# A change to a kernel

A Trainium2 kernel in raw Bass. Each change is traced through the code before it is run; then its result is given, and at the end why.

## The inputs

From the reference program:

~~~python
kernel_name = 'mk_decoder_postln_d4_seqx_r8_a9c818'
~~~

The reference program's inputs, by name, type and shape:

~~~text
x: float32 [16, 64, 128]
ctx_1024: float32 [16, 64, 128]
mask_BxSx1_ff1: float32 [16, 64, 1]
mask_BxS2_bk0: bool [16, 64]
mask_SxS2_bk1: bool [64, 64]
mask_Bx1xSxS2_ik1: int32 [16, 1, 64, 64]
L0_attn_Wq_w: float32 [128, 128]
L0_attn_Wq_b: float32 [128]
L0_attn_Wk_w: float32 [128, 128]
L0_attn_Wk_b: float32 [128]
L0_attn_Wv_w: float32 [128, 128]
L0_attn_Wv_b: float32 [128]
L0_attn_Wo_w: float32 [128, 128]
L0_attn_Wo_b: float32 [128]
L0_attn_Ww_w: float32 [16, 128]
L0_attn_Ww_b: float32 [16]
L0_attn_Wr_w: float32 [16, 128]
L0_attn_Wr_b: float32 [16]
L0_xattn_WQ: float32 [128, 128]
L0_xattn_bQ: float32 [128]
L0_xattn_WK: float32 [128, 128]
L0_xattn_bK: float32 [128]
L0_xattn_WV: float32 [128, 128]
L0_xattn_bV: float32 [128]
L0_xattn_WO: float32 [128, 128]
L0_xattn_bO: float32 [128]
L0_ffn_wqkv: float32 [2, 128, 1536]
L0_ffn_q_scale: float32 [2, 64]
L0_ffn_k_scale: float32 [2, 64]
L0_ffn_wo: float32 [2, 512, 128]
L0_ffn_ln_g: float32 [2, 128]
L0_ffn_ln_b: float32 [2, 128]
L0_ffn_w1: float32 [2, 128, 682]
L0_ffn_b1: float32 [2, 682]
L0_ffn_w2: float32 [2, 341, 128]
L0_ffn_b2: float32 [2, 128]
L1_attn_W_qkv: float32 [384, 128]
L1_xattn_Wq: float32 [128, 128]
L1_xattn_bq: float32 [128]
L1_xattn_Wk: float32 [128, 128]
L1_xattn_bk: float32 [128]
L1_xattn_Wv: float32 [128, 128]
L1_xattn_bv: float32 [128]
L1_xattn_Wo: float32 [128, 128]
L1_xattn_bo: float32 [128]
L1_ffn_scores: float32 [512, 8]
L1_ffn_expert_weights: float32 [512, 2]
L1_ffn_top_experts: int32 [512, 2]
L1_ffn_w1: float32 [128, 1024]
L1_ffn_w2: float32 [1024, 128]
L2_attn_W_in: float32 [128, 128]
L2_attn_b_in: float32 [128]
L2_attn_W_out: float32 [128, 128]
L2_attn_b_out: float32 [128]
L2_attn_decay: float32 []
L2_attn_mix: float32 []
L2_xattn_Wqkv: float32 [128, 384]
L2_xattn_bqkv: float32 [384]
L2_xattn_Wo: float32 [128, 128]
L2_xattn_bo: float32 [128]
L2_ffn_w_router: float32 [16, 128]
L2_ffn_gate_up_proj: float32 [16, 128, 512]
L2_ffn_down_proj: float32 [16, 256, 128]
L2_ffn_w_gate: float32 [256, 128]
L2_ffn_w_up: float32 [256, 128]
L2_ffn_w_down: float32 [128, 256]
L3_attn_W_q: float32 [128, 128]
L3_attn_W_k: float32 [128, 128]
L3_attn_W_v: float32 [128, 128]
L3_attn_W_o: float32 [128, 128]
L3_attn_b_o: float32 [128]
L3_attn_rel_emb: float32 [511, 8]
L3_xattn_Wq: float32 [128, 128]
L3_xattn_Wk: float32 [128, 128]
L3_xattn_Wv: float32 [128, 128]
L3_xattn_Wo: float32 [128, 128]
L3_ffn_Wg: float32 [8, 128]
L3_ffn_W1: float32 [8, 128, 512]
L3_ffn_b1: float32 [8, 512]
L3_ffn_W2: float32 [8, 512, 128]
L3_ffn_b2: float32 [8, 128]
~~~

## The kernel

This version passes the check below. Parts that the changes do not touch are left out, as marked.

~~~python
from contextlib import ExitStack
import numpy as np
import concourse.bass as bass
from concourse import mybir
ALU = mybir.AluOpType
ACT = mybir.ActivationFunctionType
F32 = mybir.dt.float32
I32 = mybir.dt.int32
U8 = mybir.dt.uint8
BF16 = mybir.dt.bfloat16
AX = mybir.AxisListType
P = 128
B, S = 16, 64
TOK = B * S
HALF = TOK // 2
NB = HALF // S
NT = HALF // P
MT = 2 * NT
MB = 2 * NB
# ... lines 20 to 22 left out
BIG = 3e38
NE2, NF2 = 16, 256
NE3, NF3 = 8, 512
# ... lines 26 to 45 left out
    at, n = {}, 0
    for name, w in names:
        at[name] = (n, w)
# ... lines 49 to 52 left out
        self.count = {}
    def __call__(self, sem, n=1):
        self.count[id(sem)] = self.count.get(id(sem), 0) + n
        return self.count[id(sem)]
    def now(self, sem):
        return self.count.get(id(sem), 0)
def lagged(steps, n):
    for i in range(n + len(steps)):
        for lag, step in enumerate(steps):
# ... lines 62 to 97 left out
LOCAL_TABLE = {"act.rn": "exp", "act.ex": "exp", "act.ug": "gelu"}
AFTER_PE, AFTER, SAME = 0.35, 0.2, 0.05
def local_plan():
    rows, queue = {}, {}
# ... lines 102 to 109 left out
    at, end, free, held, table = {q: 0 for q in queue}, {}, {}, {}, None
# ... lines 111 to 113 left out
        for step, ns in queue.items():
# ... lines 115 to 131 left out
        rank, start, n, step = min(picks, key=lambda p: p[1])
        engine, name = step.split(".")
# ... lines 134 to 136 left out
        table = LOCAL_TABLE.get(step, table)
# ... lines 138 to 157 left out
CHAIN_HALVES = ("dve.sc", "pool.ce", "act.ex", "pe.tu", "act.pt")
CHAIN_TABLE = {"act.ex": "exp", "act.up": "gelu"}
# ... lines 160 to 162 left out
    rows = []
    if name in ATT:
        src = [] if name[0] == "x" else ["x"]
# ... lines 166 to 218 left out
def chain_plan(stages):
# ... lines 220 to 224 left out
        for x2 in (0, 1) if step in ("pe.v", "pe.va") else (None,):
# ... lines 226 to 238 left out
        engine, what = step.split(".")
# ... lines 240 to 246 left out
    at, end, free, held, table = {q: 0 for q in queue}, {}, {}, {}, None
    out = {"pe": [], "act": [], "dve": [], "pool": [], "dma": []}
    for _ in jobs:
# ... lines 250 to 269 left out
        key, engine = queue[q][at[q]], q[0:q.index(".")]
# ... lines 271 to 273 left out
        table = CHAIN_TABLE.get(q, table)
# ... lines 275 to 287 left out
BLOCKS = (TOK + NE2 * (P - 1)) // P
BATCHES = [(0, 4), (4, 16), (16, BLOCKS)]
# ... lines 290 to 295 stand in the diff
    eat, ewidth = columns(EARLY)
    n_first = sum(n for _, n in FIRST)
# ... lines 298 to 305 stand in the diff
            return ctx.enter_context(nc.sbuf_tensor(name, shape, dt))
        def sem(name):
            return ctx.enter_context(nc.semaphore(name))
# ... lines 309 to 312 left out
        X = sb("X", [P, MT, P])
        X1 = sb("X1", [P, MT, P])
        XB_id = sb("XB_id", [P, MT, P + 1])
        XB = XB_id[:, :, 0:P]
        XT = sb("XT", [P, TOK])
        HT = sb("HT", [P, MB, S])
        CT = sb("CT", [P, TOK])
        Q = sb("Q", [P, 2 * VS_WIDE, 2, S])
        VX = sb("VX", [P, VS_WIDE, 16, 9])
        VX32 = sb("VX32", [P, VS_NARROW, 32, 5])
        sm = sb("sm", [P, 4, 512])
        mx = sb("mx", [P, 4, 8])
        pr = sb("pr", [P, 2, 8, 2, S])
# ... lines 326 to 328 left out
        OB = sb("OB", [P, 4, P])
        WO = sb("WO", [P, 4, 2, 2, P])
# ... lines 331 to 355 left out
        G = sb("G", [P, 4, HALF])
        col = sb("col", [P, 8, MT])
        QM = sb("QM", [P, 4, 2, 2, S])
        PM = sb("PM", [P, 4, 2, P])
        rn = sb("rn", [P, MT, 16])
        next_token = sb("next_token", [P, P])
        zero = sb("zero", [P, P])
        ones = sb("ones", [P, P])
        tri = sb("tri", [P, P])
        newrow = sb("newrow", [P, NE2, MT])
        steps24 = sb("steps24", [P, BLOCKS + 1])
        full8 = sb("full8", [P, MT])
        slot = sb("slot", [P, MT], I32)
        owner = sb("owner", [P, BLOCKS + 1], I32)
        whose = sb("whose", [P, BLOCKS + 1])
        token_of = sb("token_of", [P, BLOCKS])
        upward = sb("upward", [P, 1])
        blk = sb("blk", [P, 3, NE3])
# ... lines 374 to 379 stand in the diff
        def early_w(name, a=0, b=None):
            o, n = eat[name]
# ... lines 382 to 391 left out
        lg, one, two, tmp, sig, gate = (
# ... lines 393 to 396 left out
        before = PM[:, :, :, :].rearrange("p a b q -> p (a b q)")[:, 0:(BLOCKS + 1) * NE2].rearrange("p (j e) -> p j e", e=NE2)
        shared = [YF[:, :], HT[:, :, :].rearrange("p b k -> p (b k)")]
        XG = [pr[:, i // 8, i % 8, :, :].rearrange("p b k -> p (b k)") for i in range(16)] + [
# ... lines 400 to 402 left out
        YB = [pT[:, i // 8, i % 8, :] for i in range(16)] + [G[:, 2 + i // 4, (i % 4) * P:(i % 4 + 1) * P]
# ... lines 404 to 426 left out
            Q[:, :, :, :].rearrange("p a c q -> p (a c q)")[:, i * WIDE2:(i + 1) * WIDE2] for i in range(2)]
        e2_w = room(0, NE2 * WIDE2, "p (e n) -> p e n", e=NE2)
# ... lines 429 to 435 stand in the diff
        bank = [ctx.enter_context(nc.psum_tensor(f"bank{i}", [P, 512], F32)) for i in range(8)]
        first_in, rest_in, masks_in, f0_in, f1_in, g_in, e2_in, e3_in, wo_in = (sem(n) for n in (
            "first_in", "rest_in", "masks_in", "f0_in", "f1_in", "g_in", "e2_in", "e3_in", "wo_in"))
# ... lines 439 to 441 left out
        dve_link, act_link, pool_link = sem("dve_link"), sem("act_link"), sem("pool_link")
        pool_init, init_dve, mixed_ready, mixed_full, quad_ready, masked = (sem(n) for n in (
# ... lines 444 to 451 left out
        q_split, k_copied, k_split, exped, pt_ready, o_ready, xt_ready, ht_ready, inner_ready, rel_ready = (sem(n) for n in (
# ... lines 453 to 474 left out
        logit_full, choice_full, rank_full, gate_mid, up_mid, xe_full, block_full = (sem(n) for n in (
            "logit_full", "choice_full", "rank_full", "gate_mid", "up_mid", "xe_full", "block_full"))
        score_ready, choice_ready, silu_ready, xe_ready, first_staged, xs_ready = (sem(n) for n in (
            "score_ready", "choice_ready", "silu_ready", "xe_ready", "first_staged", "xs_ready"))
        lg_ready, one_ready, slot_ready, mid_ready, block_ready = (sem(n) for n in (
# ... lines 480 to 485 stand in the diff
        att = {
            "x0": dict(i=0, heads=16, scale=P ** -0.5, mask=0, ctx=True),
# ... lines 488 to 496 left out
        def tile(ap, t):
            return ap[:, t * P:(t + 1) * P]
# ... lines 499 to 510 left out
        def bc(ap, shape, dim):
            return ap.unsqueeze(dim).to_broadcast(shape)
# ... lines 513 to 520 left out
        def _(sp):
# ... lines 522 to 533 left out
            def output_weights(name):
                d, o = P // att[name]["heads"], at[f"{name}.o"][0]
                for c in range(2):
                    own = small[:, o:o + P].rearrange("(h c d) n -> c h d n", c=2, d=d)[c]
                    for b in range(2):
                        sp.dma_start(WO[b * S:(b + 1) * S, att[name]["i"] % 4, b, c, :], own).then_inc(wo_in, 16)
# ... lines 540 to 543 left out
            sp.wait_ge(ot_stored, 8)
            sp.dma_start(big[:, 0:a1], early[:, 0:a1]).then_inc(f0_in, 16)
            sp.dma_start(big[:, a1:a2], early[:, a1:a2]).then_inc(f1_in, 16)
# ... lines 547 to 556 stand in the diff
            for e in range(0, NE2, 4):
                sp.dma_start(e2_w[:, e:e + 4, 0:2 * NF2], gup[e:e + 4].rearrange("e p n -> p e n")).then_inc(e2_in, 16)
                for c in range(2):
                    sp.dma_start(e2_w[:, e:e + 4, 2 * NF2 + c * P:2 * NF2 + (c + 1) * P],
                                 down[e:e + 4, c * P:(c + 1) * P, :].rearrange("e p n -> p e n")).then_inc(e2_in, 16)
            def slots_in(slots, blocks):
                for i, (a, b) in enumerate(BATCHES):
                    rows = pr[:, :, :, :, :].rearrange("p z i b k -> p (z i) (b k)")
                    home = rows[:, a:b, :] if b <= 16 else sm[:, 0:2, :].rearrange("p z (i n) -> p (z i) n", n=P)[:, a - 16:b - 16, :]
                    sp.dma_start(home, slots[a * P:b * P, 0:P].rearrange("(i p) n -> p i n", p=P)).then_inc(xg_in[min(i, 1)], 16)
                sp.dma_start(token_of[:, 0:blocks].unsqueeze(2), slots[:, P:P + 1].rearrange("(i p) n -> p i n", p=P),
                             allow_slow_non_contiguous=True).then_inc(token_in, 16)
# ... lines 569 to 589 left out
            sp.wait_ge(block_full, BLOCKS)
            for e in range(0, NE3, 4):
                sp.dma_start(e3_w[:, e:e + 4, 0:NF3], e3w1[e:e + 4].rearrange("e p n -> p e n")).then_inc(e3_in, 16)
# ... lines 593 to 604 stand in the diff
                if t % 2:
                    sp.wait_ge(restored, 2 * MT + t // 2 + 1)
                else:
                    sp.wait_ge(x_ready, LAST_NORM - MT + t // 2 + 1)
                sp.dma_start(out[:, t:t + 1, :], X[:, t:t + 1, :]).then_inc(out_sent, 16)
            sp.wait_ge(out_sent, 16 * MT)
        @block.tensor
        def _(pe):
            due = Tally()
            hold = {}
            def fill(b, used_by):
                if b in hold:
                    pe.wait_ge(*hold[b])
                hold[b] = (used_by, due(used_by))
                return bank[b]
            mm = pe.matmul
            ident = w("ident")
# ... lines 622 to 658 left out
            def chain(part):
                at_ = {("x", t): f1_at[t] for t in f1_at if part == 1}
                for step, name, u, t, s_, h in planned[part]["pe"]:
# ... lines 662 to 749 left out
                    if step == "fo":
                        pe.wait_ge(on_ready, at_["on", t])
                        pe.transpose(fill(BK["fo"], o_ready)[:, 0:P], OB[:, t % 4, :], ident).then_inc(folded, 1)
                        at_["o", t] = due.now(o_ready)
                    if step == "y" and a:
# ... lines 755 to 757 left out
                        for b in range(2):
                            for c in range(2):
                                last = mm(ps[b * S:(b + 1) * S, 0:P], oT[:, t % 2, c * S:(c + 1) * S],
# ... lines 761 to 772 stand in the diff
                    pe.wait_ge(xt_ready, x_at)
                mm(fill(BK[f"up{c % 2}"], chunk_ready)[:, :], early_w("g.w1", c * P, (c + 1) * P), half(XT, 0),
# ... lines 775 to 781 left out
            def first_ffn():
                for step, l, t, n in local["pe"]:
# ... lines 784 to 870 left out
                    if step == "fy":
                        pe.wait_ge(yf_ready, n + 1)
                        pe.transpose(fill(b_[0], y_used)[:, 0:P], tile(YF, t), ident).then_inc(y_full, 1)
                    if step == "fx":
                        pe.wait_ge(x_ready, due(x_ready))
                        x_to_features(X, t, b_[0], xt_ready, x_turned)
                        f1_at[t] = due.now(xt_ready)
# ... lines 878 to 884 stand in the diff
                    last.then_inc(logit_full, 1)
            def top1_ffn():
                logits("e2.r", NE2, range(MT - 1, MT))
                def shared_up(hh, c, part):
                    b = (2 if part else 4) + c
                    mm(fill(b, mid_ready if part else silu_ready)[:, :], w("e2.u" if part else "e2.g", c * P, (c + 1) * P),
                       half(XT, hh), start=True, stop=True).then_inc(up_mid if part else gate_mid, 1)
                def take(j):
                    pe.wait_ge(xg_in[0 if j < BATCHES[0][1] else 1], 16 if j < BATCHES[0][1] else 16 * (len(BATCHES) - 1))
# ... lines 894 to 910 left out
                chosen = one[:, :, :].rearrange("p t e -> p e t")
                ps = ps[:, 0:2 * P].rearrange("p (i e t) -> p i e t", i=2, e=NE2)
                mm(ps[:, 0, :, :], tri[:, :], chosen, start=True, stop=True)
                mm(ps[:, 1, :, :], ones[:, :], chosen, start=True, stop=True).then_inc(rank_full, 1)
                for c, part in ((0, 1), (1, 0), (1, 1)):
                    shared_up(0, c, part)
                for c, part in ((0, 0), (0, 1), (1, 0), (1, 1)):
                    shared_up(1, c, part)
                for i in range(BLOCKS + 4):
                    for lag, work in ((4, down_), (2, up), (0, take)):
                        if 0 <= i - lag < BLOCKS:
# ... lines 922 to 935 stand in the diff
                        last = pe.transpose(ps[0:NE3, t * P:(t + 1) * P], gate[:, NT * hh + t, 0:NE3], ident)
                    last.then_inc(choice_full, 1)
                for hh in range(2):
                    pe.wait_ge(choice_ready, hh + 1)
                    ps = fill(hh, acc_ready)
                    for t in range(NT):
# ... lines 942 to 950 stand in the diff
                    ps = fill(2 + j % 2, h3_ready)
                    for c in range(4):
                        last = mm(tile(ps, c), tile(staged_w[j % 3], c), XE[j % 4], start=True, stop=True)
# ... lines 954 to 973 left out
        def _(act):
# ... lines 975 to 1001 left out
            def chain(part):
                for step, name, u, t, s_, h in planned[part]["act"]:
# ... lines 1004 to 1040 left out
                    if step == "o":
                        act.wait_ge(folded, due(folded))
                        act.copy(oT[:, t % 2, :], bank[BK["fo"]][:, 0:P]).then_inc(o_ready, 1)
                    if step == "x":
                        if name == "x0":
                            shifted_out(t, BK["x"])
# ... lines 1047 to 1052 stand in the diff
                for step, l, t, n in local["act"]:
                    if step in ("rn", "ex") and not exps:
                        act.preload_act_table_set("natural_log_exp_and_others")
# ... lines 1056 to 1165 left out
            def top2_ffn():
                def copied(j):
                    if j >= 4:
                        act.wait_ge(h3_full, j - 3)
                    act.wait_ge(xe_full, BLOCKS + j + 1)
                    act.copy(XE[j % 4], bank[j % 2][:, 0:P]).then_inc(xe_ready, 1)
                def gelus(j):
                    if j >= 3:
                        act.wait_ge(block_full, BLOCKS + j - 2)
                    act.wait_ge(h3_full, j + 1)
# ... lines 1176 to 1187 stand in the diff
                for i in range(BLOCKS3 + 2):
                    for lag, work in ((2, gelus), (0, copied)):
                        if 0 <= i - lag < BLOCKS3:
# ... lines 1191 to 1209 left out
        def _(dve):
            due = Tally()
            def link(ins):
                ins.then_inc(dve_link, 1)
                dve.wait_ge(dve_link, due(dve_link))
# ... lines 1215 to 1231 left out
                dve.tensor_copy(next_token[:, 1:P], w("ident", 0, P - 1))
# ... lines 1233 to 1251 left out
            def mask_x3():
                link(ts(cap3, m_ik[:, :, :], 0.0, BIG, ALU.not_equal, ALU.mult))
                ts(cap3, cap3, -1e9 / att["x3"]["scale"], None, ALU.add).then_inc(masked, 1)
            def rank_tables():
                link(dve.memset(ones[:, :], 1.0))
                link(dve.tensor_tensor_scan(tri[:, :], ones[:, :], w("ident"), 0.0, ALU.mult, ALU.add))
                link(dve.tensor_tensor_scan(steps24[:, :], ones[:, 0:BLOCKS + 1], ones[:, 0:BLOCKS + 1], 0.0, ALU.mult, ALU.add))
                link(ts(full8[:, :], w("down8"), -float(P), float(P * MT), ALU.mult, ALU.add))
                link(dve.tensor_reduce(upward[:, :], tri[:, :], AX.X, ALU.add))
                link(ts(upward[:, :], upward[:, :], -1.0, float(P), ALU.mult, ALU.add))
# ... lines 1262 to 1267 stand in the diff
                dve.wait_ge(mixed_full, 1)
                dve.tensor_copy(x2b[:, :], bank[2][:, 0:2]).then_inc(quad_ready, 1)
# ... lines 1270 to 1327 left out
            def chain(part):
                used = {}
                xt_at = {}
                for step, name, u, t, s_, h in planned[part]["dve"]:
# ... lines 1332 to 1391 left out
                    if step == "re":
# ... lines 1393 to 1400 left out
                        if name in BIASED:
                            said = xb_ready if a else xtail_ready
# ... lines 1403 to 1414 left out
                    if step == "fi":
                        if name == "gelu" and t >= NT:
                            dve.wait_ge(xt_ready, xt_at[t])
                        dve.wait_ge(rstd_ready, due(rstd_ready))
# ... lines 1419 to 1424 stand in the diff
                    tt(M1[:, i, :].rearrange("p (h d) -> p h d", d=S), z.rearrange("p (h d) -> p h d", d=S),
                       bc(rot[:, l, 2 * i, :], [P, 8, S], 1), ALU.mult)
                    swapped = bass.AP(tensor=z.tensor, offset=z.offset + 32, ap=[z.ap[0], [S, 8], [-32, 2], [1, 32]])
                    table = rot[:, l, 2 * i + 1, :].rearrange("p (c d) -> p c d", c=2)
# ... lines 1429 to 1432 left out
                for step, l, t, n in local["dve"]:
# ... lines 1434 to 1496 left out
                    if step == "fr":
                        own_norm_done(t, 4)
                        dve.wait_ge(y_full, due(y_full))
                        tt(XB[:, t, :], bank[LOCAL_BANK["fy"][0]][:, 0:P], X1[:, t, :], ALU.add).then_inc(y_used, 1)
                        dve.wait_ge(y_used, due(y_used))
                        link(tt(XB[:, t, :], XB[:, t, :], X[:, t, :], ALU.add))
                        stats(XB[:, t, :], t, 4)
                    if step == "ff":
# ... lines 1505 to 1516 stand in the diff
                dve.wait_ge(lg_ready, 1)
                choose_first(one[:, :, :], lg[:, :, :], NE2, w("down16")).then_inc(one_ready, 1)
                dve.wait_ge(one_ready, 1)
                dve.wait_ge(score_ready, 1)
                link(tt(gate[:, :, :], one[:, :, :], sig[:, :, :], ALU.mult))
                dve.tensor_reduce(col[:, 2, :], gate[:, :, :], AX.X, ALU.add).then_inc(one_ready, 1)
                dve.wait_ge(rank_full, 1)
                upto, count = bank[7][:, 0:P], bank[7][:, P:2 * P]
                flat = lambda v: v.rearrange("p a b -> p (a b)")
                by_e = lambda v: v.rearrange("p (e t) -> p e t", e=NE2)
                total, more, place = flat(sig[:, :, :]), flat(two[:, :, :]), flat(gate[:, :, :])
                need, until, base = col[:, 4:6, :], col[:, 6:8, :], col[:, 0:2, :]
# ... lines 1529 to 1557 left out
                def result(j):
                    dve.wait_ge(block_full, j + 1)
                    dve.tensor_copy(YB[j], bank[6 + j % 2][:, 0:P]).then_inc(block_ready, 1)
                for i in range(BLOCKS + 4):
                    for lag, work in ((4, result), (2, hidden), (0, copied)):
# ... lines 1563 to 1616 stand in the diff
                    if j >= 3:
                        dve.wait_ge(block_full, BLOCKS + j - 2)
                    dve.tensor_copy(b1s[:, j % 3, :], big[:, 2 * NF3:][:, bass.ds(start[j], 4)])
                    dve.tensor_copy(staged_w[j % 3], big[:, bass.ds(start[j], 2 * NF3)]).then_inc(staged, 1)
                def result(j):
                    dve.wait_ge(block_full, BLOCKS + j + 1)
                    dve.tensor_copy(YB[j], bank[4 + j % 2][:, 0:P]).then_inc(block_ready, 1)
# ... lines 1624 to 1629 stand in the diff
                def add_rows(hh, k):
                    dve.wait_ge(rel_back[2 * hh + k], 32 * MB // 4 + 16)
                    for t in range(NT * hh, NT * hh + NT):
# ... lines 1633 to 1637 left out
                for hh in range(2):
                    own = slice(NT * hh, NT * hh + NT)
# ... lines 1640 to 1647 left out
                    stt(veps[:, own, :], mv[:, own, 0:1], -1.0, rstd[:, own, :], ALU.mult, ALU.mult).then_inc(rstd_ready, 1)
                    for t in range(NT * hh, NT * hh + NT, 2):
                        ts(X[:, t, :], total_y[:, t, :], mv[:, t, 0:1], rstd[:, t, :], ALU.subtract, ALU.mult).then_inc(x_ready, 1)
# ... lines 1651 to 1653 left out
            first_ffn()
            chain(1)
# ... lines 1656 to 1661 stand in the diff
        def _(pool):
            due = Tally()
            def link(ins):
                ins.then_inc(pool_link, 1)
                pool.wait_ge(pool_link, due(pool_link))
            tt, ts = pool.tensor_tensor, pool.tensor_scalar
# ... lines 1668 to 1690 left out
            def chain(part):
                normed = [name for name in CHAINS[part] if name != "g"]
                first = due.now(x_ready)
                for step, name, u, t, s_, h in planned[part]["pool"]:
# ... lines 1695 to 1707 left out
                    if step == "kv":
                        pool.wait_ge(k_copied, due(k_copied))
                        quad = quad16[:, :] if name != "x2" else quad32[:, 4 * s_:4 * s_ + 4]
                        tt(keys(u), bc(KS[:, u % 4, :], [P, 4, P], 1), bc(quad, [P, 4, P], 2), ALU.mult).then_inc(k_split, 1)
                    if step == "ce":
                        slot = 2 * (u % 2) + h
                        pool.wait_ge(mx_ready, due(mx_ready))
                        v = sm[:, slot, :].rearrange("p (h k) -> p h k", h=8)
                        tt(v, v, bc(mx[:, slot, :], [P, 8, S], 2), ALU.subtract).then_inc(pcentered, 1)
# ... lines 1717 to 1723 stand in the diff
                for step, l, t, n in local["pool"]:
                    if step == "aq":
# ... lines 1726 to 1756 left out
            for t in range(MT):
                pool.wait_ge(xs_ready, t + 1)
                pool.indirect_dma_start(slots_x, bass.IndirectOffsetOnAxis(ap=slot[:, t:t + 1], axis=0), XB_id[:, t, :],
                                        None).then_inc(scattered, 16)
            pool.wait_ge(token_in, 16)
            for j in range(BLOCKS):
                pool.wait_ge(block_ready, j + 1)
# ... lines 1764 to 1780 stand in the diff
    q = r % S
    k = np.arange(S)
# ... lines 1783 to 1788 left out
    base = (half + 0.4 * S) / (1.4 * S)
# ... lines 1790 to 1793 left out
    two = lambda a: np.concatenate([a, a], 0)
# ... lines 1795 to 1818 left out
def kernel(**inputs):
# ... lines 1820 to 1842 left out
    fill = np.zeros(3 * P - HID, np.float32)
# ... lines 1844 to 1865 left out
    two = lambda v: cat([v, v], 0)
# ... lines 1867 to 1884 left out
    for n, a in arrays.items():
        arrays[n] = a = np.ascontiguousarray(a)
        args.append(nc.dram_tensor(n, a.shape, mybir.dt.from_np(a.dtype), kind="ExternalInput").ap())
# ... lines 1888 to 1891 left out
~~~

## The check

Each version is built for the chip and then run in the instruction-level simulator with its race detector on. The run must end, and the outputs must be finite and agree with the reference within bounds. A version can fail by a data race, a semaphore race, a deadlock, NaN or inf, wrong values, a read of memory that it has not written, or a refusal by the build. The simulator fills memory that was never written with NaN and refuses most reads of bytes that still belong to an earlier tile. The race detector takes semaphore waits and drains, with what follows from them, as order. Queue order serves between TensorE's matmuls and transposes, except in the row-tile case below; on another engine it does not order a compute instruction's write after an earlier compute instruction's read, whatever the distance. It also counts as data races, when nothing orders them, two engines on one PSUM bank and 32-partition quadrant, reads included; two matmuls from different row tiles of one tiling mode into one bank and quadrant; and two Pool instructions in which different Q7 cores both read or both write the same 16 partitions, the cores being counted from each operand's start partition. A wait on an engine's compute instruction covers its earlier compute instructions. Most reads of SBUF or PSUM bytes last written under another tensor's name are refused, padding included.

## Change 1, to the kernel above

~~~diff
--- before.py
+++ after.py
@@ -290,6 +290,9 @@
 WIDE2 = 3 * NF2
 BLOCKS3 = (2 * TOK + NE3 * (P - 1)) // P
 WIDE3 = 2 * NF3 + 4
+ROWS3 = NE3 * TOK + BLOCKS3 * P
+EARLY3 = MT // 2
+XG_GROUPS = [0, 1, 2, 3, 6, 10, BLOCKS3]
 def decoder(nc, small, early, xperm, xtok, ctxT, mrow, mcol, mtok, pad_rows, att_rows, ik_rows, exw,
             gup, down, e3w1, e3w2, out):
     at, width = columns(FIRST + REST)
@@ -298,8 +301,9 @@
     RAWS, VS_WIDE, VS_NARROW = 3, 6, 4
     slots_x = nc.dram_tensor("slots_x", (BLOCKS * P, P + 1), F32, kind="Internal").ap()
     back_y = nc.dram_tensor("back_y", (TOK + BLOCKS * P, P), F32, kind="Internal").ap()
-    slots3_x = nc.dram_tensor("slots3_x", (BLOCKS3 * P, P + 1), F32, kind="Internal").ap()
-    back3_y = nc.dram_tensor("back3_y", (2 * TOK + BLOCKS * P, P), F32, kind="Internal").ap()
+    slots3_flat = nc.dram_tensor("slots3_x", (ROWS3 * (P + 1),), F32, kind="Internal").ap()
+    slots3_x = slots3_flat.rearrange("(r n) -> r n", n=P + 1)
+    back3_y = nc.dram_tensor("back3_y", (2 * TOK + ROWS3, P), F32, kind="Internal").ap()
     scratch = nc.dram_tensor("rel_scratch", (MB, P * 512), F32, kind="Internal")
     with ExitStack() as ctx:
         def sb(name, shape, dt=F32):
@@ -374,6 +378,10 @@
         slotf = sb("slotf", [P, 2 * MT])
         slot3 = sb("slot3", [P, 2 * MT], I32)
         b1s = sb("b1s", [P, 3, 4])
+        fill3 = sb("fill3", [P, ROWS3 // P])
+        first3 = sb("first3", [P, BLOCKS3], I32)
+        base3 = sb("base3", [P, NE3])
+        trim = sb("trim", [P, P])
         def w(name, a=0, b=None):
             o, n = at[name]
             return W[:, o + a:o + (n if b is None else b)]
@@ -429,7 +437,11 @@
         e3_w = room(0, NE3 * WIDE3, "p (e n) -> p e n", e=NE3)
         staged_w = [cap[:, 0].rearrange("p b k -> p (b k)"), cap[:, 1].rearrange("p b k -> p (b k)"),
                     Q[:, :, :, :].rearrange("p a c q -> p (a c q)")[:, 0:2 * NF3]]
-        XK = WO[:, :, :, :, :].rearrange("p a b c n -> p (a b c n)")[:, 0:MT * (P + 1)].rearrange("p (t n) -> p t n", t=MT)
+        XK = [VX32[:, :, :, :].rearrange("p a h d -> p (a h d)")[:, 0:EARLY3 * (P + 1)].rearrange("p (t n) -> p t n", t=EARLY3),
+              HT[:, :, :].rearrange("p b k -> p (b k)")[:, 0:EARLY3 * (P + 1)].rearrange("p (t n) -> p t n", t=EARLY3)]
+        hot = one[:, :, :].rearrange("p a b -> p (a b)").rearrange("p (e t k) -> p t k e", e=NE3, k=2)
+        XG3 = [pr[:, :, :, :, :].rearrange("p z i b k -> p (z i b k)")[:, i * (P + 1):(i + 1) * (P + 1)] for i in range(15)] + [
+            sm[:, :, :].rearrange("p z n -> p (z n)")[:, i * (P + 1):(i + 1) * (P + 1)] for i in range(BLOCKS3 - 15)]
         H3 = [pairs[:, 1 + i, :] for i in range(3)]
         total_y = YF[:, :].rearrange("p (t n) -> p t n", t=MT)
         back_rows = [X1, HT[:, :, :].rearrange("p (t b) k -> p t (b k)", t=MT)]
@@ -480,6 +492,7 @@
             "lg_ready", "one_ready", "slot_ready", "mid_ready", "block_ready"))
         scattered, y_stored, gathered, token_in = (sem(n) for n in ("scattered", "y_stored", "gathered", "token_in"))
         xg_in = [sem(f"xg_in{i}") for i in range(2)]
+        xg3_in = [(xg_in[0], 16), (xg_in[1], 16 * (len(BATCHES) - 1)), (f0_in, 16), (f1_in, 16), (g_in, 16), (token_in, 16)]
         b2_full, h3_full, staged = (sem(n) for n in ("b2_full", "h3_full", "staged"))
         h3_ready = sem("h3_ready")
         acc_ready, row_added = (sem(n) for n in ("acc_ready", "row_added"))
@@ -547,10 +560,10 @@
             sp.dma_start(big[:, a2:ewidth], early[:, a2:ewidth]).then_inc(g_in, 16)
             sp.wait_ge(pool_init, 5)
             sp.dma_start(slots_x[:, 0:P].rearrange("(i p) n -> p i n", p=P), bc(zero[:, :], [P, BLOCKS, P], 1)).then_inc(e2_in, 16)
-            sp.dma_start(slots3_x[:, 0:P].rearrange("(i p) n -> p i n", p=P), bc(zero[:, :], [P, BLOCKS3, P], 1)).then_inc(e3_in, 16)
+            sp.dma_start(slots3_x[:, 0:P].rearrange("(i p) n -> p i n", p=P), bc(zero[:, :], [P, ROWS3 // P, P], 1)).then_inc(e3_in, 16)
             sp.wait_ge(gelu_done, 1)
             sp.wait_ge(x_ready, 5 * MT + 1)
-            sp.dma_start(slots3_x[:, P:P + 1].rearrange("(i p) n -> p i n", p=P), token_of[:, 0:BLOCKS3].unsqueeze(2),
+            sp.dma_start(slots3_x[:, P:P + 1].rearrange("(i p) n -> p i n", p=P), fill3[:, :].unsqueeze(2),
                          allow_slow_non_contiguous=True).then_inc(e3_in, 16)
             sp.dma_start(slots_x[:, P:P + 1].rearrange("(i p) n -> p i n", p=P), token_of[:, :].unsqueeze(2),
                          allow_slow_non_contiguous=True).then_inc(e2_in, 16)
@@ -593,12 +606,16 @@
                 for c in range(4):
                     sp.dma_start(e3_w[:, e:e + 4, NF3 + c * P:NF3 + (c + 1) * P], e3w2[e:e + 4, c * P:(c + 1) * P, :].rearrange(
                         "e p n -> p e n")).then_inc(e3_in, 16)
+            sp.wait_ge(slot_ready, 5)
+            first = [sp.value_load(first3[0:1, j:j + 1], min_val=0, max_val=(ROWS3 - P) * (P + 1)) for j in range(BLOCKS3)]
             sp.wait_ge(scattered, 16 * MT * 3)
-            slots_in(slots3_x, BLOCKS3)
+            for j in range(BLOCKS3):
+                group = [j >= a for a in XG_GROUPS[1:]].count(True)
+                sp.dma_start(XG3[j], slots3_flat[bass.ds(first[j], P * (P + 1))].rearrange("(p n) -> p n", n=P + 1)).then_inc(xg3_in[group][0], 16)
             sp.wait_ge(y_stored, 16 * (BLOCKS + BLOCKS3))
             for hh in range(2):
                 for k in range(2):
-                    a = k * (TOK + BLOCKS * P) + HALF * hh
+                    a = k * (TOK + ROWS3) + HALF * hh
                     sp.dma_start(back_rows[k][:, NT * hh:NT * hh + NT, :],
                                  back3_y[a:a + HALF, :].rearrange("(t p) n -> p t n", p=P)).then_inc(rel_back[2 * hh + k], 16)
             for t in range(MT):
@@ -761,12 +778,39 @@
                                           WO[:, a["i"] % 4, b, c, :], start=(c == 0), stop=(c == 1))
                         last.then_inc(y_full, 1)
                     if step == "x":
-                        if name in ("x2", "x3") and t == MT - 1:
-                            logits(*(("e2.r", NE2) if name == "x2" else ("e3.r", NE3)), range(MT - 1))
+                        if name == "x2" and t == MT - 1:
+                            logits("e2.r", NE2, range(MT - 1))
+                        if name == "x3" and t == MT - 1:
+                            logits("e3.r", NE3, range(EARLY3, MT - 1))
+                        if name == "x3" and t == MT - 2:
+                            early_ranks()
                         pe.wait_ge(x_ready, due(x_ready))
                         said = ht_ready if name == "x0" else xt_ready
                         x_to_features(X, t, BK["x"], said, x_turned)
                         at_["x", t] = due.now(said)
+                        if name == "x3" and t == EARLY3 - 1:
+                            early_at = due.now(said)
+                    if step == "v" and name == "x3" and t == MT - 2:
+                        early_logits(early_at)
+            def early_logits(x_at):
+                pe.wait_ge(xt_ready, x_at)
+                ps = fill(0, lg_ready)
+                for t in range(EARLY3):
+                    last = mm(ps[:, t * NE3:(t + 1) * NE3], tile(XT, t), w("e3.r"), start=True, stop=True)
+                last.then_inc(logit_full, 1)
+            def early_ranks():
+                pe.wait_ge(one_ready, 3)
+                due(slot_ready)
+                ps = fill(0, slot_ready)
+                ranks = ps[:, 0:EARLY3 * NE2].rearrange("p (e t k) -> p e t k", e=NE3, k=2)
+                mm(ranks, tri[:, :], hot[:, 0:EARLY3, :, :].rearrange("p t k e -> p e t k"), start=True, stop=False)
+                ranks = ps[:, 0:EARLY3 * NE2].rearrange("p (e m) -> p m e", e=NE3)
+                for m in range(2 * EARLY3 - 1):
+                    n = 2 * EARLY3 - 1 - m
+                    own = hot[:, m // 2, m % 2, :]
+                    mm(ranks[:, m + 1:, :], ones[:, :], bc(own, [P, n, NE3], 1), start=False, stop=False)
+                mm(ps[:, 0:EARLY3 * NE2].rearrange("p (e m) -> p e m", e=NE3), ident, bc(base3[:, :], [P, NE3, 2 * EARLY3], 2),
+                   start=False, stop=True).then_inc(rank_full, 1)
             def gelu_up(c, x_at):
                 if c == 0:
                     pe.wait_ge(g_in, 16)
@@ -878,7 +922,7 @@
                 pe.wait_ge(yf_ready, 2 * MT)
             def logits(name, n, tiles=range(MT)):
                 pe.wait_ge(xt_ready, due.now(xt_ready))
-                ps = bank[6] if tiles[0] else fill(6, lg_ready)
+                ps = bank[6] if tiles[0] == MT - 1 else fill(6, lg_ready)
                 for t in tiles:
                     last = mm(ps[:, t * n:(t + 1) * n], tile(XT, t), w(name), start=True, stop=True)
                 if tiles[-1] == MT - 1:
@@ -922,14 +966,17 @@
                             work(i - lag)
             def top2_ffn():
                 logits("e3.r", NE3, range(MT - 1, MT))
-                pe.wait_ge(one_ready, 3)
-                due(slot_ready)
+                pe.wait_ge(one_ready, 4)
                 ps = fill(7, slot_ready)
-                chosen = one[:, :, :].rearrange("p t (k e) -> p e k t", k=2)
-                ps = ps[:, 0:2 * P].rearrange("p (i e k t) -> p i e k t", i=2, e=NE3, k=2)
-                mm(ps[:, 0, :, :, :], tri[:, :], chosen, start=True, stop=True)
-                mm(ps[:, 1, :, :, :], ones[:, :], chosen, start=True, stop=True).then_inc(rank_full, 1)
-                pe.wait_ge(one_ready, 4)
+                own = slice(2 * EARLY3, 2 * MT)
+                incl = two[:, :, :].rearrange("p a b -> p (a b)").rearrange("p (e m) -> p e m", e=NE3)
+                ranks = ps[:, 0:(MT - EARLY3) * NE2].rearrange("p (e m) -> p e m", e=NE3)
+                mm(ranks, ident, bc(base3[:, :], [P, NE3, 2 * (MT - EARLY3)], 2), start=True, stop=False)
+                mm(ranks, ones[:, :], incl[:, :, own], start=False, stop=False)
+                mm(ranks.rearrange("p e (t k) -> p e t k", k=2), trim[:, :], hot[:, EARLY3:MT, :, :].rearrange("p t k e -> p e t k"),
+                   start=False, stop=True).then_inc(rank_full, 1)
+                mm(fill(5, slot_ready)[:, 0:NE3], ones[:, :], incl[:, :, 2 * MT - 1], start=True, stop=True).then_inc(rank_full, 1)
+                pe.wait_ge(one_ready, 5)
                 for hh in range(2):
                     ps = fill(hh, choice_ready)
                     for t in range(NT):
@@ -942,9 +989,9 @@
                         last = mm(tile(ps, t), tile(gT, NT * hh + t), w("e3.b2")[0:NE3, :], start=True, stop=True)
                     last.then_inc(b2_full, 1)
                 def take(j):
-                    first = j < BATCHES[0][1]
-                    pe.wait_ge(xg_in[0 if first else 1], 32 if first else 32 * (len(BATCHES) - 1))
-                    pe.transpose(fill(j % 2, xe_ready)[:, 0:P], XG[j], ident).then_inc(xe_full, 1)
+                    group = [j >= a for a in XG_GROUPS[1:]].count(True)
+                    pe.wait_ge(xg3_in[group][0], xg3_in[group][1] + 16 * (XG_GROUPS[group + 1] - XG_GROUPS[group]))
+                    pe.transpose(fill(j % 2, xe_ready)[:, 0:P], XG3[j][:, 0:P], ident).then_inc(xe_full, 1)
                 def up(j):
                     pe.wait_ge(xe_ready, BLOCKS + j + 1)
                     pe.wait_ge(staged, j + 1)
@@ -1047,6 +1094,12 @@
                         else:
                             act.wait_ge(x_turned, due(x_turned))
                             act.copy(tile(XT, t), bank[BK["x"]][:, 0:P]).then_inc(xt_ready, 1)
+                        if name == "x3":
+                            act.copy(XB[:, t, :], X[:, t, :]).then_inc(xs_ready, 1)
+                            act.copy(XK[t // EARLY3][:, t % EARLY3, 0:P], X[:, t, :]).then_inc(xs_ready, 1)
+                    if step == "ex" and name == "x3" and t == MT - 1 and h == 1:
+                        act.wait_ge(logit_full, 2)
+                        act.copy(lg[:, 0:EARLY3, 0:NE3], bank[0][:, 0:EARLY3 * NE3].rearrange("p (t e) -> p t e", t=EARLY3)).then_inc(lg_ready, 1)
             def first_ffn():
                 act.wait_ge(zeroed, 1)
                 exps = False
@@ -1176,12 +1229,9 @@
                     for c in range(4):
                         last = act.activation(tile(H3[j % 3], c), tile(bank[2 + j % 2], c), ACT.Gelu, bias=b1s[:, j % 3, c:c + 1])
                     last.then_inc(h3_ready, 1)
-                for t in range(MT):
-                    act.copy(XB[:, t, :], X[:, t, :]).then_inc(xs_ready, 1)
-                act.wait_ge(lg_ready, 3)
+                act.wait_ge(lg_ready, 5)
                 act.activation(col[:, 4, :], col[:, 3, :], ACT.Exp).then_inc(score_ready, 1)
-                for t in range(MT):
-                    act.copy(XK[:, t, 0:P], X[:, t, :]).then_inc(xs_ready, 1)
+                act.preload_act_table_set("gelu_and_others")
                 for hh in range(2):
                     act.wait_ge(choice_full, hh + 1)
                     act.copy(half(gT, hh), bank[hh][0:NE3, :]).then_inc(choice_ready, 1)
@@ -1262,6 +1312,11 @@
                 link(ts(token_of[:, :], steps24[:, 0:BLOCKS], float(P), upward[:, :], ALU.mult, ALU.add))
                 ts(token_of[:, :].bitcast(I32), token_of[:, :], float(TOK - P), None, ALU.add)
                 ts(XB_id[:, :, P].bitcast(I32), full8[:, :], upward[:, :], None, ALU.add)
+                link(tt(trim[:, :], tri[:, :], ones[:, :], ALU.subtract))
+                link(ts(base3[:, :], w("down8"), -float(TOK), float(TOK * NE3 - 1), ALU.mult, ALU.add))
+                link(dve.tensor_tensor_scan(fill3[:, :], ones[:, 0:ROWS3 // P], ones[:, 0:ROWS3 // P], 0.0, ALU.mult, ALU.add))
+                link(ts(fill3[:, :], fill3[:, :], float(P), upward[:, :], ALU.mult, ALU.add))
+                ts(fill3[:, :].bitcast(I32), fill3[:, :], float(TOK - P), None, ALU.add)
                 link(dve.memset(newrow[:, :, :], 1.0))
                 link(dve.memset(newrow[:, :, 0:1], 0.0))
             def query_bias():
@@ -1419,6 +1474,30 @@
                         finish(X[:, t, :] if name == "gelu" and t >= NT else res[:, t % 4, :], t)
                         if name != "x0":
                             xt_at[t] = due(xt_ready)
+                    if name == "x3":
+                        if step == "v" and t == MT - 1:
+                            early_first()
+                        if step == "re" and t == MT - 2:
+                            early_second()
+                        if step == "re" and t == MT - 1:
+                            early_slots()
+            early = slice(0, EARLY3)
+            def early_first():
+                l8, one8 = lg[:, early, 0:NE3], hot[:, early, 0, :]
+                dve.wait_ge(lg_ready, 2)
+                link(choose_first(one8, l8, NE3, w("down8"), early, 2))
+                stt(l8, one8, -BIG, l8, ALU.mult, ALU.add).then_inc(lg_ready, 1)
+            def early_second():
+                dve.wait_ge(lg_ready, 3)
+                choose_first(hot[:, early, 1, :], lg[:, early, 0:NE3], NE3, w("down8"), early).then_inc(one_ready, 1)
+            def early_slots():
+                n = EARLY3 * NE2
+                place = sig[:, :, :].rearrange("p a b -> p (a b)")[:, 0:n]
+                by_e = lambda v: v.rearrange("p (e t k) -> p e t k", e=NE3, k=2)
+                dve.wait_ge(rank_full, 2)
+                link(tt(by_e(place), by_e(bank[0][:, 0:n]), hot[:, early, :, :].rearrange("p t k e -> p e t k"), ALU.mult))
+                link(dve.tensor_reduce(slotf[:, 0:2 * EARLY3], place.rearrange("p (e m) -> p m e", e=NE3), AX.X, ALU.add))
+                dve.tensor_copy(slot3[:, 0:2 * EARLY3], slotf[:, 0:2 * EARLY3]).then_inc(slot_ready, 1)
             def first_ffn():
                 def products(l, t, n, i):
                     z = RAW[:, n % RAWS, i, :]
@@ -1505,12 +1584,14 @@
                         dve.wait_ge(rstd_ready, rstd_before + order_in("pool", "fs", n))
                         finish(XB[:, t, :], t, 4)
                         due(xt_ready)
-            def choose_first(dst, src, n, table):
-                link(dve.tensor_reduce(col[:, 0, :], src, AX.X, ALU.max))
-                link(tt(tmp[:, :, 0:n], src, bc(col[:, 0, :], [P, MT, n], 2), ALU.is_equal))
-                link(tt(tmp[:, :, 0:n], tmp[:, :, 0:n], bc(table, [P, MT, n], 1), ALU.mult))
-                link(dve.tensor_reduce(col[:, 1, :], tmp[:, :, 0:n], AX.X, ALU.max))
-                return tt(dst, tmp[:, :, 0:n], bc(col[:, 1, :], [P, MT, n], 2), ALU.is_equal)
+            def choose_first(dst, src, n, table, own=slice(0, MT), top=0):
+                size = [P, own.stop - own.start, n]
+                at, best, seen = tmp[:, own, 0:n], col[:, top, own], col[:, 1, own]
+                link(dve.tensor_reduce(best, src, AX.X, ALU.max))
+                link(tt(at, src, bc(best, size, 2), ALU.is_equal))
+                link(tt(at, at, bc(table, size, 1), ALU.mult))
+                link(dve.tensor_reduce(seen, at, AX.X, ALU.max))
+                return tt(dst, at, bc(seen, size, 2), ALU.is_equal)
             def top1_ffn():
                 dve.wait_ge(logit_full, 1)
                 dve.tensor_copy(lg[:, :, :], bank[6][:, 0:MT * NE2].rearrange("p (t e) -> p t e", t=MT)).then_inc(lg_ready, 1)
@@ -1563,54 +1644,67 @@
                         if 0 <= i - lag < BLOCKS:
                             work(i - lag)
             def top2_ffn():
-                dve.wait_ge(logit_full, 2)
-                l8, g8, one8, two8 = lg[:, :, 0:NE3], gate[:, :, 0:NE3], one[:, :, 0:NE3], one[:, :, NE3:2 * NE3]
-                dve.tensor_copy(l8, bank[6][:, 0:MT * NE3].rearrange("p (t e) -> p t e", t=MT)).then_inc(lg_ready, 1)
-                dve.wait_ge(lg_ready, 2)
-                link(choose_first(one8, l8, NE3, w("down8")))
-                link(dve.tensor_copy(col[:, 2, :], col[:, 0, :]))
+                late = slice(EARLY3, MT)
+                l8, one8, two8 = lg[:, late, 0:NE3], hot[:, late, 0, :], hot[:, late, 1, :]
+                dve.memset(newrow[:, 1:NE2:2, 0:1], 1.0).then_inc(init_dve, 1)
+                ts(XK[1][:, :, P].bitcast(I32), XB_id[:, late, P].bitcast(I32), float(TOK + ROWS3), None, ALU.add).then_inc(init_dve, 1)
+                dve.wait_ge(init_dve, 3)
+                dve.wait_ge(logit_full, 3)
+                dve.tensor_copy(l8, bank[6][:, EARLY3 * NE3:MT * NE3].rearrange("p (t e) -> p t e", t=MT - EARLY3)).then_inc(lg_ready, 1)
+                dve.wait_ge(lg_ready, 4)
+                link(choose_first(one8, l8, NE3, w("down8"), late, 2))
                 link(stt(l8, one8, -BIG, l8, ALU.mult, ALU.add))
-                choose_first(two8, l8, NE3, w("down8")).then_inc(one_ready, 1)
+                link(choose_first(two8, l8, NE3, w("down8"), late))
                 dve.wait_ge(one_ready, 3)
+                flat = lambda v: v.rearrange("p a b -> p (a b)")
+                dve.tensor_tensor_scan(flat(two[:, :, :]), flat(newrow[:, :, :]), flat(one[:, :, :]), 0.0, ALU.mult,
+                                       ALU.add).then_inc(one_ready, 1)
                 tt(col[:, 3, :], col[:, 0, :], col[:, 2, :], ALU.subtract).then_inc(lg_ready, 1)
-                dve.memset(newrow[:, 1:NE2:2, 0:1], 1.0).then_inc(init_dve, 1)
-                ts(XK[:, :, P].bitcast(I32), XB_id[:, :, P].bitcast(I32), float(TOK + BLOCKS * P), None, ALU.add).then_inc(init_dve, 1)
-                dve.wait_ge(init_dve, 3)
-                dve.wait_ge(rank_full, 2)
-                upto, count = bank[7][:, 0:P], bank[7][:, P:2 * P]
-                flat = lambda v: v.rearrange("p a b -> p (a b)")
-                by_e = lambda v: v.rearrange("p (e m) -> p e m", e=NE3)
-                total, more, place = flat(sig[:, :, :]), flat(two[:, :, :])[:, 0:NE3 * MT], flat(tmp[:, :, :])
-                need, until, base = blk[:, 0, :], blk[:, 1, :], blk[:, 2, :]
-                link(dve.tensor_tensor_scan(total, flat(newrow[:, :, :]), count, 0.0, ALU.mult, ALU.add))
-                link(tt(by_e(more), bc(by_e(total)[:, :, 2 * MT - 1], [P, NE3, MT], 2), bc(full8[:, :], [P, NE3, MT], 1), ALU.is_gt))
-                link(dve.tensor_reduce(need, by_e(more), AX.X, ALU.add))
+                dve.wait_ge(rank_full, 3)
+                n = (MT - EARLY3) * NE2
+                place = flat(sig[:, :, :])[:, n:2 * n]
+                by_e = lambda v: v.rearrange("p (e t k) -> p e t k", e=NE3, k=2)
+                link(tt(by_e(place), by_e(bank[7][:, 0:n]), hot[:, late, :, :].rearrange("p t k e -> p e t k"), ALU.mult))
+                link(dve.tensor_reduce(slotf[:, MT:2 * MT], place.rearrange("p (e m) -> p m e", e=NE3), AX.X, ALU.add))
+                dve.tensor_copy(slot3[:, MT:2 * MT], slotf[:, MT:2 * MT]).then_inc(slot_ready, 1)
+                dve.wait_ge(rank_full, 4)
+                count = bank[5][:, 0:NE3]
+                need, until, more = blk[:, 0, :], blk[:, 1, :], flat(sig[:, :, :])[:, 0:NE3 * MT].rearrange("p (e i) -> p e i", e=NE3)
+                link(tt(more, bc(count, [P, NE3, MT], 2), bc(full8[:, :], [P, NE3, MT], 1), ALU.is_gt))
+                link(dve.tensor_reduce(need, more, AX.X, ALU.add))
                 link(dve.tensor_tensor_scan(until, ones[:, 0:NE3], need, 0.0, ALU.mult, ALU.add))
-                link(tt(base, until, need, ALU.subtract))
-                link(stt(by_e(total), bc(base, [P, NE3, 2 * MT], 2), float(P), by_e(total), ALU.mult, ALU.add))
-                link(tt(place, total, count, ALU.subtract))
-                link(tt(place, place, upto, ALU.add))
-                by_ekt = place.rearrange("p (e k t) -> p e k t", e=NE3, k=2)
-                link(tt(by_ekt, by_ekt, one[:, :, :].rearrange("p t (k e) -> p e k t", k=2), ALU.mult))
-                link(dve.tensor_reduce(slotf[:, :], by_e(place).rearrange("p e m -> p m e"), AX.X, ALU.add))
-                ts(slot3[:, :], slotf[:, :], -1.0, None, ALU.add).then_inc(slot_ready, 1)
-                over = PM[:, :, :, :].rearrange("p a b q -> p (a b q)")[:, 0:BLOCKS3 * NE3].rearrange("p (j e) -> p j e", e=NE3)
+                over, start_of = (PM[:, :, :, :].rearrange("p a b q -> p (a b q)")[:, i * BLOCKS3 * NE3:(i + 1) * BLOCKS3 * NE3].rearrange(
+                    "p (j e) -> p j e", e=NE3) for i in range(2))
                 link(tt(over, bc(until, [P, BLOCKS3, NE3], 1), bc(steps24[:, 0:BLOCKS3], [P, BLOCKS3, NE3], 2), ALU.is_lt))
+                link(tt(start_of, over, bc(until, [P, BLOCKS3, NE3], 1), ALU.mult))
                 link(dve.tensor_reduce(whose[:, 0:BLOCKS3], over, AX.X, ALU.add))
-                ts(owner[:, 0:BLOCKS3], whose[:, 0:BLOCKS3], float(NE3 - 1), float(WIDE3), ALU.min, ALU.mult).then_inc(slot_ready, 1)
+                ts(owner[:, 0:BLOCKS3], whose[:, 0:BLOCKS3], float(NE3 - 1), float(WIDE3), ALU.min, ALU.mult)
+                firstf = token_of[:, 0:BLOCKS3]
+                link(dve.tensor_reduce(firstf, start_of, AX.X, ALU.max))
+                link(tt(firstf, steps24[:, 0:BLOCKS3], firstf, ALU.subtract))
+                link(ts(whose[:, 0:BLOCKS3], whose[:, 0:BLOCKS3], float(TOK), -float(P), ALU.mult, ALU.add))
+                link(stt(firstf, firstf, float(P), whose[:, 0:BLOCKS3], ALU.mult, ALU.add))
+                ts(first3[:, :], firstf, float(P + 1), None, ALU.mult).then_inc(slot_ready, 1)
                 dve.wait_ge(score_ready, 2)
                 link(ts(col[:, 5, :], col[:, 4, :], 1.0, None, ALU.add))
                 link(dve.reciprocal(col[:, 5, :], col[:, 5, :]))
                 link(tt(col[:, 6, :], col[:, 5, :], col[:, 4, :], ALU.mult))
-                link(tt(g8, one8, bc(col[:, 5, :], [P, MT, NE3], 2), ALU.mult))
-                link(tt(two[:, :, 0:NE3], two8, bc(col[:, 6, :], [P, MT, NE3], 2), ALU.mult))
+                g8 = gate[:, :, 0:NE3]
+                link(tt(g8, hot[:, :, 0, :], bc(col[:, 5, :], [P, MT, NE3], 2), ALU.mult))
+                link(tt(two[:, :, 0:NE3], hot[:, :, 1, :], bc(col[:, 6, :], [P, MT, NE3], 2), ALU.mult))
                 tt(g8, g8, two[:, :, 0:NE3], ALU.add).then_inc(one_ready, 1)
+                dve.wait_ge(slot_ready, 5)
+                start = []
+                def owner_of(j):
+                    start.append(dve.value_load(owner[0:1, j:j + 1], min_val=0, max_val=(NE3 - 1) * WIDE3))
+                for j in range(5):
+                    owner_of(j)
                 for hh in range(2):
                     dve.wait_ge(b2_full, hh + 1)
                     tt(total_y[:, NT * hh:NT * hh + NT, :], bank[hh][:, :].rearrange("p (t n) -> p t n", t=NT),
                        X[:, NT * hh:NT * hh + NT, :], ALU.add).then_inc(acc_ready, 1)
-                dve.wait_ge(slot_ready, 4)
-                start = [dve.value_load(owner[0:1, j:j + 1], min_val=0, max_val=(NE3 - 1) * WIDE3) for j in range(BLOCKS3)]
+                for j in range(5, 12):
+                    owner_of(j)
                 dve.wait_ge(e3_in, 16 * 12)
                 link(dve.tensor_copy(e3_w[:, :, 2 * NF3:WIDE3], w("e3.b1").rearrange("p (e c) -> p e c", e=NE3)))
                 def fetch(j):
@@ -1624,6 +1718,8 @@
                 for i in range(BLOCKS3 + 3):
                     if i < BLOCKS3:
                         fetch(i)
+                    if i + 12 < BLOCKS3:
+                        owner_of(i + 12)
                     if i >= 3:
                         result(i - 3)
                 dve.wait_ge(acc_ready, 2)
@@ -1656,6 +1752,7 @@
             top1_ffn()
             link(rel_rows())
             mask_x3()
+            ts(XK[0][:, :, P].bitcast(I32), XB_id[:, 0:EARLY3, P].bitcast(I32), float(TOK + ROWS3), None, ALU.add)
             chain(2)
             top2_ffn()
         @block.gpsimd
@@ -1717,7 +1814,17 @@
                     if step == "rs":
                         pool.wait_ge(var_ready, due(var_ready))
                         rstds(t)
+                if part == 2:
+                    pool.wait_ge(slot_ready, 3)
+                    pool.wait_ge(e3_in, 16 * 12)
+                    sent(0, 2 * EARLY3)
                 due(x_ready, MT * len(normed))
+            def sent(a, b):
+                for m in range(a, b):
+                    t = m // 2
+                    row = XK[t // EARLY3][:, t % EARLY3, :] if m % 2 else XB_id[:, t, :]
+                    pool.wait_ge(xs_ready, MT + m + 1)
+                    pool.indirect_dma_start(slots3_x, bass.IndirectOffsetOnAxis(ap=slot3[:, m:m + 1], axis=0), row, None).then_inc(scattered, 16)
             def first_ffn():
                 var_before = due.now(var_ready)
                 due(var_ready, 3 * MT)
@@ -1764,17 +1871,11 @@
                 pool.indirect_dma_start(back_y, bass.IndirectOffsetOnAxis(ap=token_of[:, j:j + 1].bitcast(I32), axis=0), YB[j],
                                         None).then_inc(y_stored, 16)
             chain(2)
-            pool.wait_ge(slot_ready, 3)
-            pool.wait_ge(e3_in, 16 * 12)
-            for m in range(2 * MT):
-                rows = XB_id if m < MT else XK
-                pool.wait_ge(xs_ready, MT + m + 1)
-                pool.indirect_dma_start(slots3_x, bass.IndirectOffsetOnAxis(ap=slot3[:, m:m + 1], axis=0), rows[:, m % MT, :],
-                                        None).then_inc(scattered, 16)
-            pool.wait_ge(token_in, 32)
+            pool.wait_ge(slot_ready, 4)
+            sent(2 * EARLY3, 2 * MT)
             for j in range(BLOCKS3):
                 pool.wait_ge(block_ready, BLOCKS + j + 1)
-                pool.indirect_dma_start(back3_y, bass.IndirectOffsetOnAxis(ap=token_of[:, j:j + 1].bitcast(I32), axis=0), YB[j],
+                pool.indirect_dma_start(back3_y, bass.IndirectOffsetOnAxis(ap=XG3[j][:, P:P + 1].bitcast(I32), axis=0), YB[j],
                                         None).then_inc(y_stored, 16)
 def tables():
     r = np.arange(P)
~~~

### Trace

1. Hunks in order.
 - Constants `ROWS3`, `EARLY3`, `XG_GROUPS`; DRAM `slots3_flat` and `back3_y` enlarged.
 - New SBUF `fill3`, `first3`, `base3`, `trim`; `XK` moves to VX32 and HT; `hot` views `one`; `XG3` over `pr` and `sm`; `xg3_in` reuses six semaphores.
 - SP: zero and token fill of all ROWS3 rows, dynamic loads through `first3`, new offset `a`.
 - PE: `early_logits` and `early_ranks` on bank 0; late ranks on bank 7; counts on bank 5; `take` by group.
 - ACT: copies to XB and XK at step "x"; logits copy at "ex"; preload of a table set.
 - DVE: tables, three early routines, general `choose_first`, rewritten `top2_ffn`, XK id columns.
 - Pool: `sent` in two parts; y scatter indexed by column P of XG3.

2. Sizes. TOK=1024, MT=8, EARLY3=4. BLOCKS and BLOCKS3 are both 23 (3056//128, 3064//128). ROWS3=8192+2944=11136, or 87 blocks. `fill3` uses `ones[:, 0:87]`, within 128. XK needs 4*129=516; VX32 has 640 and HT 1024. XG3 puts 15*129=1935 in `pr` (2048) and 8*129=1032 in `sm` (2048). XG3[22] thus reaches 8 elements into `sm[:, 2]`, where the old home stopped at 1024. Does another top-2 buffer live there? The definition of XE (lines 400 to 402) is left out, so this stays open.

3. Early rank arithmetic. `full8` is -128*down8+1024, a block start, so down8 is 8..1 and base3 is 1024e-1. `tri[p,f]` is 1 for f>=p, and the matmul contracts p, giving inclusive counts. The loop m=0..6 adds ones times column m to columns m+1..7; m=6 adds to one column. The first matmul has start=True over all 64 columns, so every later one accumulates, as the Trainium skill's PSUM page states for has_written. Result: 1024e-1+rank, masked by `hot` and summed over e. Correct.

4. Late ranks. `newrow` begins with zeros at the first element of all 16 groups of eight; `newrow[:, 1:NE2:2, 0:1]` set to 1 leaves one reset per 16 elements, one expert. `two` gets inclusive counts over (t,k). `trim` is -1 where p>f, so ones*incl + trim*hot counts all earlier entries plus this tile through partition f. The base is added once. Late slots therefore continue after early ones without collision. Bank 5 gets `incl[..., 15]`, the total. Correct.

5. Block starts. For block j, step is j+1, `over` marks until<=j, and the maximum of `start_of` is the owner's first block. `firstf` becomes 128*(j+1-start)+1024*owner-128. For j=0 that is 0 when expert 0 has tokens. For trailing blocks owner is 8, total at least 16, so the last start is at most 8192+6*128, inside 11136-128. Times 129 it stays at or below 1,420,032, exact in fp32. `owner` clamps at 7. Fine.

6. Token columns. fill3[p,i]=1024+128i+p: distinct dump rows up to 12159. XB_id carries token id, XK adds 1024+11136. `back3_y` has 2048+11136 rows and SP reads at `k * (TOK + ROWS3)`. Agreed. Unfilled rows have zero X from the 87-block DMA, so no NaN enters there.

7. lg_ready. Top-1 makes 1; ACT's bank 0 copy 2; `early_first` 3; the bank 6 copy 4; the subtraction 5. PE's second fill of bank 6 tallies 3 although its reader gives 4. Could a later fill overwrite bank 6 too early? Printed top-2 fills use 7, 5, hh, 0/1 and 2/3, and results come from 4/5; none takes 6. ACT waits 5. Closed.

8. Other counters. one_ready is 3 at `early_second`, 4 at the scan, 5 at the gates; PE waits 3, 4, 5. slot_ready is 3, 4, 5; PE's `due` gives 2, then bank 0 fill 3, bank 7 fill 4, bank 5 fill 5. logit_full is 1, 2, 3; rank_full 1, then 2 early, 3 late, 4 counts. e3_in is 2 fills + 2 + 8 = 12. All agree.

9. Group semaphores. Group sizes are 1, 1, 1, 3, 4, 13. Previous values are 16, 32, 16, 16, 16, 16. j=0 waits xg_in[0] for 32; j=3 waits f1_in for 64; j=22 waits token_in for 224. Each wait asks the full group, so partial increments of several DMAs cannot satisfy it, the hazard the Trainium skill's DMA page describes.

10. Deadlock. Does DVE wait on itself? `early_first` at v(7) needs ACT's ex(7,1), which needs PE's v(6) and DVE's scores. That needs the plan to put DVE sc(7,1) before v(7); likewise v(7) must precede re(6), and `early_at` needs x(3) before v(6). The planner's orders are left out. After that, `early_ranks` at x(6) waits for re(6), already needed by x(6) itself; re(7) waits for rank_full 2, and PE does not need re(7) before x(6) as printed. No cycle is visible. Bank 0's use by chain steps is also left out.

11. Data order of XK. DVE writes XK[0] column P before chain(2); Pool's wait on slot_ready 3 is on a later DVE instruction and covers it. XK[1] column P is covered by slot_ready 4. ACT's copies follow `x_turned`, hence X written, and xs_ready rises XB then XK per tile, matching m=2t, 2t+1 in `sent`. VX32 in chain(2): `kv` uses quad32 only for x2, which supports x3 being wide. HT is next overwritten by SP after y_stored, long after the scatters.

12. Reuse. `two` is overwritten by gates only after rank_full 4, when PE has read incl. `sig` halves for early and late differ, and `more` follows the early reduce. `token_of` as `firstf` is rewritten only after x3 was computed from the gathered top-1 rows, so its offset readers are done. Pool's XG3 offsets follow block_ready, whose chain contains PE's wait for that load. SP overwrites `pr` and `sm` after all scatters. The storage of lg, one, tmp and sig is left out.

13. Legality. DVE instructions have one PSUM operand each; rank outputs are 64 columns; Pool touches no PSUM. SP holds 23 loaded registers, as DVE did in one list before; whether SP has that many is not settled by the Trainium skill.

14. Weighing. No printed line produces a fault. The riskiest new access is the early router inside the chain, on bank 0 and DVE's v(7); its fill holds and the counts 2, 3 close it as far as printed. Remaining risk lies in the plan order and the `sm[:, 2]` overhang. The forecast is a pass.

Verdict before the run: it passes the check (chance of passing: 68 in 100).

### Result

The version passed the check. It also gave the right result on a Trainium2 chip.

## Why change 1 passed

A near version failed with a data race:

~~~text
PsumBankConflict: PSUM bank conflict (core 0): DVE READ(bank7) and the earlier PE WRITE(bank7) both use PSUM bank 7, partitions 0-31, and nothing orders them: the earlier instruction is PE instruction #4302 and engine DVE is only synchronized with PE instructions through #4301.
Prior Instruction I-7146 :  PE Matmult out=[dt.float32@bank7_set+128:[[512, 128], [1, 8]]] in=[dt.float32@QM_set+271:[[1024, 128], [16, 8]], dt.float32@ones_set:[[128, 128], [1, 128]]] start_tensor_calc=True stop_tensor_calc=True tile_size=(128, 128) tile_position=(0, 0)  update:S[rank_full]++1
[cut]
~~~

From that version to this one:

~~~diff
--- before.py
+++ after.py
@@ -976,5 +976,5 @@
                 mm(ranks.rearrange("p e (t k) -> p e t k", k=2), trim[:, :], hot[:, EARLY3:MT, :, :].rearrange("p t k e -> p e t k"),
                    start=False, stop=True).then_inc(rank_full, 1)
-                mm(ps[:, P:P + NE3], ones[:, :], incl[:, :, 2 * MT - 1], start=True, stop=True).then_inc(rank_full, 1)
+                mm(fill(5, slot_ready)[:, 0:NE3], ones[:, :], incl[:, :, 2 * MT - 1], start=True, stop=True).then_inc(rank_full, 1)
                 pe.wait_ge(one_ready, 5)
                 for hh in range(2):
@@ -1669,5 +1669,5 @@
                 dve.tensor_copy(slot3[:, MT:2 * MT], slotf[:, MT:2 * MT]).then_inc(slot_ready, 1)
                 dve.wait_ge(rank_full, 4)
-                count = bank[7][:, P:P + NE3]
+                count = bank[5][:, 0:NE3]
                 need, until, more = blk[:, 0, :], blk[:, 1, :], flat(sig[:, :, :])[:, 0:NE3 * MT].rearrange("p (e i) -> p e i", e=NE3)
                 link(tt(more, bc(count, [P, NE3, MT], 2), bc(full8[:, :], [P, NE3, MT], 1), ALU.is_gt))
~~~

The place most easily broken is the end of the late ranking. PE marks the ranks in bank 7 done with `rank_full` 3, and DVE then reads `bank[7][:, 0:n]` after `dve.wait_ge(rank_full, 3)`. PE goes straight on to the counts matmul, which DVE awaits only with `dve.wait_ge(rank_full, 4)`.

The near version wrote those counts to `ps[:, P:P + NE3]`, columns 128 to 135 of the same bank. Its message names that matmul, I-7146, `bank7_set+128` with 8 columns, updating `rank_full`, as PE #4302. DVE was synchronized only through #4301, likely the `trim` matmul. The DVE reader is not printed by id; it is likely the `place` multiply. Disjoint columns do not help: the Trainium skill's PSUM page and the check both count a bank and 32-partition quadrant, not addresses.

Here `fill(5, slot_ready)[:, 0:NE3]` puts the counts in bank 5, and DVE reads `bank[5][:, 0:NE3]` after `rank_full` 4, so PE may write counts while DVE reads ranks. Later PE writes to bank 5 are held back by `pe.wait_ge(one_ready, 5)`, since DVE raises 5 only after its count read. Bank 7's own hold is `slot_ready` 4, raised after the rank read.

The trace in hindsight. The forecast was right. No step's conclusion proved false. Step 2 misstates one bound without effect: the old `home` in `sm` takes blocks 0 to 6 of 128 elements and so stops at 896, not 1024.

The pass rests on the counts of steps 8 and 9, which recount correctly. Step 1 records bank 7 for the late ranks and bank 5 for the counts, and steps 4 and 8 count on it, yet none asks whether PE's counts matmul can run beside DVE's rank read, the risk the near version failed on. Step 14 ranked the early router on bank 0 as riskiest instead.

The result settles for the simulator what rested on left-out lines: the planner orders in step 10, the `sm[:, 2]` overhang in step 2, the storage of `lg`, `one`, `tmp` and `sig` in step 12, and bank 0's use by chain steps. The chip gave the right result too. SP's 23 loaded values in step 13 built.

To carry over. When a producer's result is split into two semaphore steps so that a reader can start after the first, check that the second matmul writes a different PSUM bank from the one being read; disjoint columns of one bank and quadrant still conflict.
